# Cut and transpose handshakes recounted in tiles, with a finer-grained start-up for the first batch

A Trainium2 kernel in raw Bass, reviewed for correctness before it was run.

## The reference

~~~python
import numpy as np
import jax
import jax.numpy as jnp
def _softmax(x, axis=-1):
    return jax.nn.softmax(x, axis=axis)
def _gelu(x):
    return jax.nn.gelu(x, approximate=True)
def _silu(x):
    return jax.nn.silu(x)
def _sigmoid(x):
    return jax.nn.sigmoid(x)
def _layernorm(x, axis=-1, eps=1e-05):
    m = jnp.mean(x, axis=axis, keepdims=True)
    v = jnp.var(x, axis=axis, keepdims=True)
    return (x - m) / jnp.sqrt(v + eps)
def _scatter_add(tgt, idx, src, axis=0):
    return tgt.at[idx].add(src)
def _segment_sum(src, seg, n):
    return jax.ops.segment_sum(src, seg, n)
kernel_name = 'mk_cond_resid_d1_seqx_r2_9d988c'
def setup_inputs(seed: int=0):
    np.random.seed(seed)
    _w = jnp.asarray
    def _rec_inputs():
        import jax
        import jax.numpy as jnp
        _rk = jax.random.key(seed)
        x = -0.0001546 + 1 * jax.random.normal(jax.random.fold_in(_rk, 1), (32, 512, 512), jnp.float32)
        _lenS = 512 - jax.random.randint(jax.random.fold_in(_rk, 7), (32,), 0, max(1, 512 // 4) + 1, jnp.int32)
        _lenS2 = 512 - jax.random.randint(jax.random.fold_in(_rk, 8), (32,), 0, max(1, 512 // 4) + 1, jnp.int32)
        itok_B_1_98 = jax.random.randint(jax.random.fold_in(_rk, 11), (32,), 1, 99, jnp.int32)
        return (x, itok_B_1_98)
    x, itok_B_1_98 = _rec_inputs()
    def _L0_cond_setup():
        import jax, jax.numpy as jnp
        import numpy as np
        B = 128
        D = 512
        K = 100
        key = jax.random.key(seed)
        kx, kt, ks = jax.random.split(key, 3)
        x = jax.random.normal(kx, (B, D, D), dtype=jnp.float32)
        T = jax.random.normal(kt, (K, D, D), dtype=jnp.float32)
        fwd_steps = jax.random.randint(ks, (B,), 1, K + 1, dtype=jnp.int64)
        return {'x': x, 'fwd_steps': fwd_steps, 'T': T}
    _L0_cond_all = _L0_cond_setup()
    _L0_cond_in = {k: v for k, v in _L0_cond_all.items() if k in ('T',)}
    del _L0_cond_all
    return {'x': x, 'itok_B_1_98': itok_B_1_98, 'L0_cond_T': _L0_cond_in['T']}
def reference(x, itok_B_1_98, L0_cond_T):
    import jax
    import jax.numpy as jnp
    def _L0_cond_ref(x, fwd_steps, T):
        import jax, jax.numpy as jnp
        import numpy as np
        B = 128
        D = 512
        K = 100
        Tb = T[fwd_steps - 1]
        return jnp.einsum('bij,bjk->bik', Tb, x)
    x = x + _L0_cond_ref(x, itok_B_1_98, L0_cond_T)
    return x
_drawn_inputs = setup_inputs
def setup_inputs(seed=0):
    import zlib
    import numpy as np
    out = dict(_drawn_inputs(seed))
    spreads = {}
    factors = {}
    for name, (base, spread) in spreads.items():
        noise = np.random.default_rng([zlib.crc32(name.encode()), seed]).standard_normal(out[name].shape)
        drawn = base * np.exp(spread * noise) if base else spread * noise
        out[name] = jnp.asarray(drawn.astype(out[name].dtype))
    for name, factor in factors.items():
        out[name] = (out[name] * factor).astype(out[name].dtype)
    return out
~~~

## The kernel before

This version passed the check below.

~~~python
import concourse.bass as bass
from concourse import mybir
from contextlib import ExitStack
P = 128
BLOCK = 32
QUADS = P // BLOCK
SLOTS = 4
CUTS = 2
PAIR = 2
SP_QUADS, ACT_QUADS = (0, 1), (2, 3)
def gathered_matmul_residual(nc: bass.Bass, x: bass.AP, itok: bass.AP, table: bass.AP, out: bass.AP):
    fp32 = mybir.dt.float32
    fp32r = mybir.dt.float32r
    int32 = mybir.dt.int32
    ALU = mybir.AluOpType
    B, D, N = x.shape
    K = table.shape[0]
    TILES = D // P
    PAIRS = TILES // PAIR
    ROWS = D // BLOCK
    COLS = D // QUADS
    LOOPS = B // SLOTS
    LOADED = 16 * QUADS
    assert D % P == 0 and N * 4 == 2048 and TILES == QUADS and B % SLOTS == 0 and SLOTS % CUTS == 0 and LOOPS > 1
    x_quads = x.rearrange("b (a c r) n -> b a r c n", a=QUADS, r=BLOCK)
    out_quads = out.rearrange("b (a c r) n -> b a r c n", a=QUADS, r=BLOCK)
    table_quads = table.rearrange("k (i s) (a j) -> k a s i j", s=BLOCK, a=QUADS)
    with ExitStack() as ctx:
        def sb(name, shape, dt):
            return ctx.enter_context(nc.sbuf_tensor(name, shape, dt))
        def sem(name):
            return ctx.enter_context(nc.semaphore(name))
        x_in = [sb(f"x_in{s}", [P, TILES, N], fp32) for s in range(SLOTS)]
        t_in = [sb(f"t_in{s}", [P, ROWS, COLS], fp32) for s in range(SLOTS)]
        y_out = [sb(f"y_out{s}", [P, TILES, N], fp32) for s in range(SLOTS)]
        t_t = sb("t_t", [P, TILES, D], fp32)
        x_high = [sb(f"x_high{s}", [P, TILES, N], fp32r) for s in range(CUTS)]
        x_low = [sb(f"x_low{s}", [P, TILES, N], fp32r) for s in range(CUTS)]
        t_high = [sb(f"t_high{s}", [P, TILES, D], fp32r) for s in range(CUTS)]
        t_low = [sb(f"t_low{s}", [P, TILES, D], fp32r) for s in range(CUTS)]
        token = sb("token", [1, B], int32)
        shifted = sb("shifted", [1, B], fp32)
        wrap = sb("wrap", [1, B], fp32)
        wrapped = sb("wrapped", [1, B], fp32)
        row = sb("row", [1, B], int32)
        y_sum = [ctx.enter_context(nc.psum_tensor(f"y_sum{s}", [P, TILES, N], fp32)) for s in range(CUTS)]
        token_loaded = sem("token_loaded")
        shifted_ready = sem("shifted_ready")
        wrap_ready = sem("wrap_ready")
        wrapped_ready = sem("wrapped_ready")
        row_ready = sem("row_ready")
        x_loaded = [sem(f"x_loaded{s}") for s in range(SLOTS)]
        t_loaded = [sem(f"t_loaded{s}") for s in range(SLOTS)]
        y_stored = [sem(f"y_stored{s}") for s in range(SLOTS)]
        t_t_ready = sem("t_t_ready")
        t_high_ready = sem("t_high_ready")
        t_low_ready = sem("t_low_ready")
        x_high_ready = sem("x_high_ready")
        x_low_ready = sem("x_low_ready")
        product_ready = sem("product_ready")
        y_ready = sem("y_ready")
        block = ctx.enter_context(nc.Block())
        def load_x(queue, quads, b, s):
            for a in quads:
                queue.dma_start(x_in[s][a * BLOCK:(a + 1) * BLOCK], x_quads[b, a]).then_inc(x_loaded[s], 16)
        def rows_of(queue, g):
            _, matrices = nc.values_load_multi_w_load_instructions(
                row[0:1, bass.ds(g * SLOTS, SLOTS)], engines=(queue.engine,), min_val=0, max_val=K - 1)
            return matrices
        def load_t(queue, quads, k, s):
            for a in quads:
                queue.dma_start(t_in[s][a * BLOCK:(a + 1) * BLOCK], table_quads[k, a]).then_inc(t_loaded[s], 16)
        def store_y(queue, quads, b, s):
            for a in quads:
                queue.dma_start(out_quads[b, a], y_out[s][a * BLOCK:(a + 1) * BLOCK]).then_inc(y_stored[s], 16)
        def first_loads(queue, quads):
            load_x(queue, quads, 0, 0)
            queue.wait_ge(row_ready, 1)
            matrices = rows_of(queue, 0)
            load_t(queue, quads, matrices[0], 0)
            return matrices
        def more_first_loads(queue, quads, s, matrices):
            load_t(queue, quads, matrices[s], s)
            load_x(queue, quads, s, s)
        def reload_t(queue, quads, r, s, matrices):
            queue.wait_ge(t_t_ready, (r + 1) * PAIRS)
            load_t(queue, quads, matrices[s], s)
        def store_and_reload_x(queue, quads, r, s, reload):
            queue.wait_ge(y_ready, (r + 1 + CUTS) * TILES)
            store_y(queue, quads, r, s)
            if reload:
                load_x(queue, quads, r + SLOTS, s)
        def store_last(queue, quads):
            for m in range(TILES):
                queue.wait_ge(y_ready, (B - 1 + CUTS) * TILES + m + 1)
                for a in quads:
                    queue.dma_start(out_quads[B - 1, a][:, m], y_out[SLOTS - 1][a * BLOCK:(a + 1) * BLOCK, m]
                                    ).then_inc(y_stored[SLOTS - 1], 16)
        @block.sync
        def _(sp):
            sp.dma_start(token[:], itok.rearrange("(o b) -> o b", o=1)).then_inc(token_loaded, 16)
            matrices = first_loads(sp, SP_QUADS)
            for s in range(1, SLOTS):
                more_first_loads(sp, SP_QUADS, s, matrices)
            with sp.Fori(0, LOOPS - 1) as g:
                matrices = rows_of(sp, g + 1)
                for s in range(SLOTS):
                    reload_t(sp, SP_QUADS, g * SLOTS + s, s, matrices)
                    store_and_reload_x(sp, SP_QUADS, g * SLOTS + s, s, True)
            for s in range(SLOTS - 1):
                store_and_reload_x(sp, SP_QUADS, B - SLOTS + s, s, False)
            store_last(sp, SP_QUADS)
            for s in range(SLOTS - 1):
                sp.wait_ge(y_stored[s], LOADED * (1 + LOOPS))
            sp.wait_ge(y_stored[SLOTS - 1], LOADED * (LOOPS + TILES))
        @block.tensor
        def _(pe):
            def multiply(m, c, cut):
                low, high = [t[cut][:, c, m * P:(m + 1) * P] for t in (t_low, t_high)]
                bank = y_sum[cut][:, m]
                nc.tensor.matmul(bank, low, x_high[cut][:, c], start=(c == 0), stop=False)
                nc.tensor.matmul(bank, high, x_low[cut][:, c], start=False, stop=False)
                return nc.tensor.matmul(bank, high, x_high[cut][:, c], start=False, stop=(c == TILES - 1))
            def multiply_batch(r, cut):
                for c in range(TILES):
                    if c % PAIR == 0:
                        pe.wait_ge(t_low_ready, r * PAIRS + c // PAIR + 1)
                        pe.wait_ge(x_low_ready, r * PAIRS + c // PAIR + 1)
                    for m in range(TILES):
                        if c == 0 and m % PAIR == 0:
                            pe.wait_ge(y_ready, r * TILES + m + PAIR)
                        last = multiply(m, c, cut)
                        if c == TILES - 1:
                            last.then_inc(product_ready, 1)
            with pe.Fori(0, LOOPS - 1) as g:
                for s in range(SLOTS):
                    multiply_batch(g * SLOTS + s, s % CUTS)
            for s in range(SLOTS - 1):
                multiply_batch(B - SLOTS + s, s % CUTS)
            pe.wait_ge(t_low_ready, B * PAIRS)
            pe.wait_ge(x_low_ready, B * PAIRS)
            pe.wait_ge(y_ready, B * TILES)
            for m in range(TILES):
                for c in range(TILES):
                    last = multiply(m, c, (B - 1) % CUTS)
                last.then_inc(product_ready, 1)
        @block.scalar
        def _(act):
            def cut_high(g, s, between=lambda: None):
                def of_t(h):
                    tiles = slice(h * PAIR, (h + 1) * PAIR)
                    act.wait_ge(t_t_ready, (g * SLOTS + s) * PAIRS + h + 1)
                    nc.scalar.copy(t_high[s % CUTS][:, tiles], t_t[:, tiles]).then_inc(t_high_ready, 1)
                of_t(0)
                act.wait_ge(x_loaded[s], LOADED * (g + 1))
                for h in range(PAIRS):
                    tiles = slice(h * PAIR, (h + 1) * PAIR)
                    nc.scalar.copy(x_high[s % CUTS][:, tiles], x_in[s][:, tiles]).then_inc(x_high_ready, 1)
                between()
                for h in range(1, PAIRS):
                    of_t(h)
            matrices = first_loads(act, ACT_QUADS)
            cut_high(0, 0, lambda: more_first_loads(act, ACT_QUADS, 1, matrices))
            cut_high(0, 1, lambda: more_first_loads(act, ACT_QUADS, 2, matrices))
            more_first_loads(act, ACT_QUADS, 3, matrices)
            with act.Fori(0, LOOPS - 1) as g:
                matrices = rows_of(act, g + 1)
                for s in range(SLOTS):
                    r = g * SLOTS + s
                    act.wait_ge(product_ready, (r + 1) * TILES)
                    cut_high(g + (s + CUTS) // SLOTS, (s + CUTS) % SLOTS,
                             lambda: reload_t(act, ACT_QUADS, r, s, matrices))
                    store_and_reload_x(act, ACT_QUADS, r, s, True)
            for s in range(SLOTS - 1):
                if s + CUTS < SLOTS:
                    act.wait_ge(product_ready, (B - SLOTS + s + 1) * TILES)
                    cut_high(LOOPS - 1, s + CUTS)
                store_and_reload_x(act, ACT_QUADS, B - SLOTS + s, s, False)
            store_last(act, ACT_QUADS)
        @block.gpsimd
        def _(pool):
            def cut_low_x(b, s):
                for h in range(PAIRS):
                    tiles = slice(h * PAIR, (h + 1) * PAIR)
                    pool.wait_ge(x_high_ready, b * PAIRS + h + 1)
                    nc.gpsimd.tensor_tensor(x_low[s % CUTS][:, tiles], x_in[s][:, tiles],
                                            x_high[s % CUTS][:, tiles].bitcast(fp32), ALU.subtract).then_inc(x_low_ready, 1)
            with pool.Fori(0, LOOPS) as g:
                for s in range(SLOTS):
                    cut_low_x(g * SLOTS + s, s)
        @block.vector
        def _(dve):
            dve.sem_inc(y_ready, CUTS * TILES)
            for s in range(SLOTS):
                dve.sem_inc(y_stored[s], LOADED)
            dve.wait_ge(token_loaded, 16)
            nc.vector.tensor_scalar(shifted[:], token[:], -1.0, None, ALU.add).then_inc(shifted_ready, 1)
            dve.wait_ge(shifted_ready, 1)
            nc.vector.tensor_scalar(wrap[:], shifted[:], 0.0, float(K), ALU.is_lt, ALU.mult).then_inc(wrap_ready, 1)
            dve.wait_ge(wrap_ready, 1)
            nc.vector.tensor_tensor(wrapped[:], shifted[:], wrap[:], ALU.add).then_inc(wrapped_ready, 1)
            dve.wait_ge(wrapped_ready, 1)
            nc.vector.tensor_scalar(row[:], wrapped[:], 0.0, float(K - 1), ALU.max, ALU.min).then_inc(row_ready, 1)
            def transpose(b, s, h, overwrites=True):
                if overwrites:
                    dve.wait_ge(t_low_ready, (b - 1) * PAIRS + h + 1)
                for c in range(h * PAIR, (h + 1) * PAIR):
                    last = nc.vector.transpose(
                        t_t[:, c].rearrange("p (m a s) -> p a m s", a=QUADS, s=BLOCK),
                        t_in[s][:, :, c * BLOCK:(c + 1) * BLOCK].rearrange("p (a m) r -> p a m r", a=QUADS))
                last.then_inc(t_t_ready, 1)
            def cut_low_t(b, s, h):
                tiles = slice(h * PAIR, (h + 1) * PAIR)
                dve.wait_ge(t_high_ready, b * PAIRS + h + 1)
                nc.vector.tensor_tensor(t_low[s % CUTS][:, tiles], t_t[:, tiles],
                                        t_high[s % CUTS][:, tiles].bitcast(fp32), ALU.subtract).then_inc(t_low_ready, 1)
            def add_x(r, s, m, tiles):
                dve.wait_ge(product_ready, r * TILES + m + tiles)
                nc.vector.tensor_tensor(y_out[s][:, m:m + tiles], y_sum[s % CUTS][:, m:m + tiles],
                                        x_in[s][:, m:m + tiles], ALU.add).then_inc(y_ready, tiles)
            def step(g, s, ahead):
                r = g * SLOTS + s
                b, b_g, b_s = r + CUTS, g + (s + CUTS) // SLOTS, (s + CUTS) % SLOTS
                if ahead:
                    dve.wait_ge(t_loaded[b_s], LOADED * (b_g + 1))
                for h in range(PAIRS):
                    if ahead:
                        transpose(b, b_s, h)
                    if h == 0:
                        dve.wait_ge(y_stored[s], LOADED * (g + 1))
                    add_x(r, s, h * PAIR, PAIR)
                    if ahead:
                        cut_low_t(b, b_s, h)
            for s in range(CUTS):
                dve.wait_ge(t_loaded[s], LOADED)
                for h in range(PAIRS):
                    transpose(s, s, h, overwrites=s > 0)
                for h in range(PAIRS):
                    cut_low_t(s, s, h)
            with dve.Fori(0, LOOPS - 1) as g:
                for s in range(SLOTS):
                    step(g, s, True)
            for s in range(SLOTS - 1):
                step(LOOPS - 1, s, s + CUTS < SLOTS)
            dve.wait_ge(y_stored[SLOTS - 1], LOADED * LOOPS)
            for m in range(TILES):
                add_x(B - 1, SLOTS - 1, m, 1)
_INS = ["x", "itok_B_1_98", "L0_cond_T"]
def kernel(**inputs):
    import numpy as _np
    import concourse.bacc as _bacc
    from concourse import mybir as _mybir
    from concourse.bass_utils import run_bass_kernel_spmd as _run
    nc = _bacc.Bacc("TRN2", target_bir_lowering=False, num_devices=1)
    arrays, args = {}, []
    for name in _INS:
        a = _np.ascontiguousarray(inputs[name])
        arrays[f"in_{name}"] = a
        args.append(nc.dram_tensor(f"in_{name}", a.shape, _mybir.dt.from_np(a.dtype), kind="ExternalInput").ap())
    out = nc.dram_tensor("out", inputs["x"].shape, _mybir.dt.float32, kind="ExternalOutput").ap()
    gathered_matmul_residual(nc, *args, out)
    return _run(nc, [arrays], core_ids=[0]).results[0]["out"]
~~~

## The change

The five semaphores linking the table transpose, the high/low cuts and the matmuls now count single 128-row tiles instead of pairs, so one count serves steps of one tile or two. The first batch uses single-tile steps: each transposed tile is cut high on ScalarE, cut low on VectorE and passed to TensorE while the next tile is transposed. ScalarE cuts the first x before it needs the table, and the loads for slot 1 are issued between the small copies. Later batches keep their pair-sized instructions.

~~~diff
--- before.py
+++ after.py
@@ -15,9 +15,8 @@
     ALU = mybir.AluOpType
     B, D, N = x.shape
     K = table.shape[0]
     TILES = D // P
-    PAIRS = TILES // PAIR
     ROWS = D // BLOCK
     COLS = D // QUADS
     LOOPS = B // SLOTS
     LOADED = 16 * QUADS
@@ -82,9 +81,9 @@
         def more_first_loads(queue, quads, s, matrices):
             load_t(queue, quads, matrices[s], s)
             load_x(queue, quads, s, s)
         def reload_t(queue, quads, r, s, matrices):
-            queue.wait_ge(t_t_ready, (r + 1) * PAIRS)
+            queue.wait_ge(t_t_ready, (r + 1) * TILES)
             load_t(queue, quads, matrices[s], s)
         def store_and_reload_x(queue, quads, r, s, reload):
             queue.wait_ge(y_ready, (r + 1 + CUTS) * TILES)
             store_y(queue, quads, r, s)
@@ -122,11 +121,11 @@
                 nc.tensor.matmul(bank, high, x_low[cut][:, c], start=False, stop=False)
                 return nc.tensor.matmul(bank, high, x_high[cut][:, c], start=False, stop=(c == TILES - 1))
             def multiply_batch(r, cut):
                 for c in range(TILES):
+                    pe.wait_ge(t_low_ready, r * TILES + c + 1)
                     if c % PAIR == 0:
-                        pe.wait_ge(t_low_ready, r * PAIRS + c // PAIR + 1)
-                        pe.wait_ge(x_low_ready, r * PAIRS + c // PAIR + 1)
+                        pe.wait_ge(x_low_ready, r * TILES + c + PAIR)
                     for m in range(TILES):
                         if c == 0 and m % PAIR == 0:
                             pe.wait_ge(y_ready, r * TILES + m + PAIR)
                         last = multiply(m, c, cut)
@@ -136,32 +135,37 @@
                 for s in range(SLOTS):
                     multiply_batch(g * SLOTS + s, s % CUTS)
             for s in range(SLOTS - 1):
                 multiply_batch(B - SLOTS + s, s % CUTS)
-            pe.wait_ge(t_low_ready, B * PAIRS)
-            pe.wait_ge(x_low_ready, B * PAIRS)
+            pe.wait_ge(t_low_ready, B * TILES)
+            pe.wait_ge(x_low_ready, B * TILES)
             pe.wait_ge(y_ready, B * TILES)
             for m in range(TILES):
                 for c in range(TILES):
                     last = multiply(m, c, (B - 1) % CUTS)
                 last.then_inc(product_ready, 1)
         @block.scalar
         def _(act):
+            def cut_high_t(b, s, c, tiles):
+                act.wait_ge(t_t_ready, b * TILES + c + tiles)
+                nc.scalar.copy(t_high[s % CUTS][:, c:c + tiles], t_t[:, c:c + tiles]).then_inc(t_high_ready, tiles)
+            def cut_high_x(g, s):
+                act.wait_ge(x_loaded[s], LOADED * (g + 1))
+                for c in range(0, TILES, PAIR):
+                    nc.scalar.copy(x_high[s % CUTS][:, c:c + PAIR], x_in[s][:, c:c + PAIR]).then_inc(x_high_ready, PAIR)
             def cut_high(g, s, between=lambda: None):
-                def of_t(h):
-                    tiles = slice(h * PAIR, (h + 1) * PAIR)
-                    act.wait_ge(t_t_ready, (g * SLOTS + s) * PAIRS + h + 1)
-                    nc.scalar.copy(t_high[s % CUTS][:, tiles], t_t[:, tiles]).then_inc(t_high_ready, 1)
-                of_t(0)
-                act.wait_ge(x_loaded[s], LOADED * (g + 1))
-                for h in range(PAIRS):
-                    tiles = slice(h * PAIR, (h + 1) * PAIR)
-                    nc.scalar.copy(x_high[s % CUTS][:, tiles], x_in[s][:, tiles]).then_inc(x_high_ready, 1)
+                cut_high_t(g * SLOTS + s, s, 0, PAIR)
+                cut_high_x(g, s)
                 between()
-                for h in range(1, PAIRS):
-                    of_t(h)
+                cut_high_t(g * SLOTS + s, s, PAIR, PAIR)
             matrices = first_loads(act, ACT_QUADS)
-            cut_high(0, 0, lambda: more_first_loads(act, ACT_QUADS, 1, matrices))
+            cut_high_x(0, 0)
+            cut_high_t(0, 0, 0, 1)
+            load_t(act, ACT_QUADS, matrices[1], 1)
+            cut_high_t(0, 0, 1, 1)
+            load_x(act, ACT_QUADS, 1, 1)
+            for c in range(2, TILES):
+                cut_high_t(0, 0, c, 1)
             cut_high(0, 1, lambda: more_first_loads(act, ACT_QUADS, 2, matrices))
             more_first_loads(act, ACT_QUADS, 3, matrices)
             with act.Fori(0, LOOPS - 1) as g:
                 matrices = rows_of(act, g + 1)
@@ -179,13 +183,13 @@
             store_last(act, ACT_QUADS)
         @block.gpsimd
         def _(pool):
             def cut_low_x(b, s):
-                for h in range(PAIRS):
-                    tiles = slice(h * PAIR, (h + 1) * PAIR)
-                    pool.wait_ge(x_high_ready, b * PAIRS + h + 1)
-                    nc.gpsimd.tensor_tensor(x_low[s % CUTS][:, tiles], x_in[s][:, tiles],
-                                            x_high[s % CUTS][:, tiles].bitcast(fp32), ALU.subtract).then_inc(x_low_ready, 1)
+                for c in range(0, TILES, PAIR):
+                    tiles = slice(c, c + PAIR)
+                    pool.wait_ge(x_high_ready, b * TILES + c + PAIR)
+                    nc.gpsimd.tensor_tensor(x_low[s % CUTS][:, tiles], x_in[s][:, tiles], x_high[s % CUTS][:, tiles].bitcast(fp32),
+                                            ALU.subtract).then_inc(x_low_ready, PAIR)
             with pool.Fori(0, LOOPS) as g:
                 for s in range(SLOTS):
                     cut_low_x(g * SLOTS + s, s)
         @block.vector
@@ -200,21 +204,21 @@
             dve.wait_ge(wrap_ready, 1)
             nc.vector.tensor_tensor(wrapped[:], shifted[:], wrap[:], ALU.add).then_inc(wrapped_ready, 1)
             dve.wait_ge(wrapped_ready, 1)
             nc.vector.tensor_scalar(row[:], wrapped[:], 0.0, float(K - 1), ALU.max, ALU.min).then_inc(row_ready, 1)
-            def transpose(b, s, h, overwrites=True):
+            def transpose(b, s, c, tiles, overwrites=True):
                 if overwrites:
-                    dve.wait_ge(t_low_ready, (b - 1) * PAIRS + h + 1)
-                for c in range(h * PAIR, (h + 1) * PAIR):
-                    last = nc.vector.transpose(
+                    dve.wait_ge(t_low_ready, (b - 1) * TILES + c + tiles)
+                for c in range(c, c + tiles):
+                    nc.vector.transpose(
                         t_t[:, c].rearrange("p (m a s) -> p a m s", a=QUADS, s=BLOCK),
-                        t_in[s][:, :, c * BLOCK:(c + 1) * BLOCK].rearrange("p (a m) r -> p a m r", a=QUADS))
-                last.then_inc(t_t_ready, 1)
-            def cut_low_t(b, s, h):
-                tiles = slice(h * PAIR, (h + 1) * PAIR)
-                dve.wait_ge(t_high_ready, b * PAIRS + h + 1)
-                nc.vector.tensor_tensor(t_low[s % CUTS][:, tiles], t_t[:, tiles],
-                                        t_high[s % CUTS][:, tiles].bitcast(fp32), ALU.subtract).then_inc(t_low_ready, 1)
+                        t_in[s][:, :, c * BLOCK:(c + 1) * BLOCK].rearrange("p (a m) r -> p a m r", a=QUADS)
+                    ).then_inc(t_t_ready, 1)
+            def cut_low_t(b, s, c, tiles):
+                dve.wait_ge(t_high_ready, b * TILES + c + tiles)
+                nc.vector.tensor_tensor(t_low[s % CUTS][:, c:c + tiles], t_t[:, c:c + tiles],
+                                        t_high[s % CUTS][:, c:c + tiles].bitcast(fp32), ALU.subtract
+                                        ).then_inc(t_low_ready, tiles)
             def add_x(r, s, m, tiles):
                 dve.wait_ge(product_ready, r * TILES + m + tiles)
                 nc.vector.tensor_tensor(y_out[s][:, m:m + tiles], y_sum[s % CUTS][:, m:m + tiles],
                                         x_in[s][:, m:m + tiles], ALU.add).then_inc(y_ready, tiles)
@@ -222,22 +226,27 @@
                 r = g * SLOTS + s
                 b, b_g, b_s = r + CUTS, g + (s + CUTS) // SLOTS, (s + CUTS) % SLOTS
                 if ahead:
                     dve.wait_ge(t_loaded[b_s], LOADED * (b_g + 1))
-                for h in range(PAIRS):
+                for c in range(0, TILES, PAIR):
                     if ahead:
-                        transpose(b, b_s, h)
-                    if h == 0:
+                        transpose(b, b_s, c, PAIR)
+                    if c == 0:
                         dve.wait_ge(y_stored[s], LOADED * (g + 1))
-                    add_x(r, s, h * PAIR, PAIR)
+                    add_x(r, s, c, PAIR)
                     if ahead:
-                        cut_low_t(b, b_s, h)
-            for s in range(CUTS):
-                dve.wait_ge(t_loaded[s], LOADED)
-                for h in range(PAIRS):
-                    transpose(s, s, h, overwrites=s > 0)
-                for h in range(PAIRS):
-                    cut_low_t(s, s, h)
+                        cut_low_t(b, b_s, c, PAIR)
+            dve.wait_ge(t_loaded[0], LOADED)
+            for c in range(TILES):
+                transpose(0, 0, c, 1, overwrites=False)
+                if c > 0:
+                    cut_low_t(0, 0, c - 1, 1)
+            cut_low_t(0, 0, TILES - 1, 1)
+            dve.wait_ge(t_loaded[1], LOADED)
+            for c in range(0, TILES, PAIR):
+                transpose(1, 1, c, PAIR)
+            for c in range(0, TILES, PAIR):
+                cut_low_t(1, 1, c, PAIR)
             with dve.Fori(0, LOOPS - 1) as g:
                 for s in range(SLOTS):
                     step(g, s, True)
             for s in range(SLOTS - 1):
~~~

## The check

The check is the build for the chip, then a run in the instruction-level simulator with its race detector on. The run must end, and the outputs must be finite and agree with the reference within bounds. The ways it can end:

A. it passes
B. a data race: two accesses to the same memory (SBUF, PSUM or DRAM) that nothing orders, a PSUM bank conflict among them
C. a semaphore race: a wait that different increments can meet, or an increment or clear that is not ordered with a wait and can change what the wait sees
D. deadlock or hang: instructions wait on each other for ever, whether the build finds the cycle, the simulator stops, or the run times out
E. NaN or inf turns up in an output or on the way
F. wrong values: finite, but they differ from the reference by more than the check allows
G. a read of memory that was never written or still holds another tile's data, or an access out of bounds
H. the build refuses the kernel: no space, an operand or instruction that the hardware rules do not allow, or a check of the builder such as low-precision accumulation
I. the chip stops the program with an error

## The review, before the run

With these shapes B=32, TILES=4, PAIR=2, SLOTS=4, CUTS=2, LOOPS=8 and LOADED=64.

**Count totals.**
- `t_t_ready` gains 1 on every transpose, so 4 per batch.
- `t_high_ready` gains `tiles`: four 1s for batch 0, then 2+2.
- `t_low_ready` follows the same pattern.
- `x_high_ready` and `x_low_ready` gain 2+2 per batch.
- All five reach 128 = `B * TILES`, which is what the last PE waits ask. No use of the deleted `PAIRS` remains.

**Batch 0 chain.** DVE transposes tile 0 (`t_t_ready`=1), then tile 1 (2), then `cut_low_t(0, 0, 0, 1)` waits for `t_high_ready` ≥ 1. ACT runs `cut_high_x(0, 0)`, which needs only `x_loaded[0]` ≥ 64 from loads already issued. It then runs `cut_high_t(0, 0, 0, 1)` on `t_t_ready` ≥ 1. Tiles 1 to 3 repeat this at 2, 3 and 4, and neither engine waits on later work of the other.

**Slot 1 loads.** ACT issues `load_t(act, ACT_QUADS, matrices[1], 1)` after the tile 0 copy and `load_x` after tile 1. DVE asks for `t_loaded[1]` only after batch 0's last low cut, which needs `t_high_ready` ≥ 4. ACT reaches that without waiting on slot 1. Both halves of the quads are still loaded exactly once.

**Batch 1.** `transpose(1, 1, 0, PAIR)` waits for `t_low_ready` ≥ 2 and the second pair for ≥ 4, both already met. ACT waits for `t_t_ready` ≥ 6 and 8; DVE waits for `t_high_ready` ≥ 6 and 8. Both transposes precede both low cuts, so ACT's second wait closes.

**Steady state, batch 2.** The transpose waits for `t_low_ready` ≥ 6 and 8, ACT for `t_t_ready` ≥ 10 and 12, and DVE for `t_high_ready` ≥ 10 and 12. ACT's `product_ready` ≥ 4 comes from PE on batch 0, which needs only batch 0's cuts. No cycle.

**`t_t` reuse.** `(b - 1) * TILES + c + tiles` proves the low cut of those tiles finished, and that cut itself waited for ACT's copy. Both readers are done before the overwrite.

**Same-engine read after write on DVE.** The Trainium skill's VectorE page says the pipeline flush does not make this safe. Here `cut_low_t` waits on `t_high_ready`, which follows ACT's wait on that tile's transpose, so a semaphore chain covers it.

**`t_in` reload.** `(r + 1) * TILES` is the fourth transpose of batch r. All increments come from one in-order engine, so no other increment can satisfy the wait.

**PE reads.** `r * TILES + c + 1` covers tile c. After batch 0 the count steps by 2, so odd targets are crossed rather than hit, which a ≥ wait permits. `x_low_ready` ≥ `r * TILES + c + PAIR` on even c covers c and c+1. `t_high` and `x_high` are covered transitively.

**Cut buffer reuse.** ACT rewrites `t_high` and `x_high` for batch r+2 after `product_ready` ≥ `(r + 1) * TILES`. The low writers wait on counts raised after that. Safe.

**PSUM, `y_out`, `x_in`.** The `y_ready`, `product_ready` and `y_stored` formulas are untouched. PE's `r*4+m+2` still matches 8 initial counts plus batch r−2's additions.

**Python and operands.** `for c in range(c, c + tiles)` builds the range before rebinding `c`, and the wait above it uses the original value. Single-tile slices are `[128, 1, 512]`, and the arithmetic is unchanged.

**Builder.** Increments by 2 are now placed on ACT and Pool instructions. The passing version already used `then_inc(y_ready, tiles)` with 2 on DVE, so the form is accepted. PE has more register-valued waits, but only four distinct values per batch.

The least trusted place is the batch 0 to batch 1 handover, where one-tile steps meet pair steps. The values 2, 4, 6 and 8 line up there.

Chances: A 93%, B 2%, C 1.5%, D 1.5%, E 0.3%, F 0.7%, G 0.3%, H 0.5%, I 0.2%.

Forecast: A

## The result

The version passed the check.

## Why

The change does two things: it rescales five counters from pairs to tiles, and it reorders the first batch. Both halves keep every wait reachable and every reuse ordered. Here B=32, TILES=4, PAIR=2, SLOTS=4, CUTS=2.

**Units.** Producers add exactly the tiles they finish: `.then_inc(t_t_ready, 1)` per transpose, `.then_inc(t_high_ready, tiles)`, `.then_inc(t_low_ready, tiles)`, `.then_inc(x_high_ready, PAIR)` and `.then_inc(x_low_ready, PAIR)`. Each total is 4 per batch and 128 at the end, which `pe.wait_ge(t_low_ready, B * TILES)` and its `x_low_ready` twin ask for. Had `x_high_ready` kept an increment of 1, it could have reached at most 64 against waits up to 128, and Pool could never finish.

**Table slot reload.** `queue.wait_ge(t_t_ready, (r + 1) * TILES)` is the fourth transpose of batch r. Left at `(r + 1) * PAIRS`, the wait for batch 0 would have passed at 2. The DMA could then overwrite `t_in` before the last two transposes had read it.

**First batch.** In code order, ACT runs `cut_high_x(0, 0)`, then `cut_high_t(0, 0, 0, 1)`, the slot 1 `load_t`, tile 1, `load_x`, and tiles 2 and 3. DVE transposes tile c and then cuts low tile c − 1, with the last low cut after its loop. ACT waits for `t_t_ready` at 1, 2, 3, 4; DVE waits for `t_high_ready` at 1, 2, 3, 4. Each awaited transpose stands before DVE's matching wait. `cut_high_x` depends only on x loads that both queues issue before they wait for `row_ready`. Without `cut_low_t(0, 0, TILES - 1, 1)`, `t_low_ready` would have stopped at 3, and DVE's own second batch 1 transpose pair, which asks for 4, would have blocked.

**`t_t`, held once.** `dve.wait_ge(t_low_ready, (b - 1) * TILES + c + tiles)` guards each overwrite. The low cut it counts had waited for ACT's copy of the same tiles, so both readers are finished. The one unguarded case, `overwrites=False`, is batch 0, where `t_t` holds nothing yet.

**Pair waits over single increments.** ACT's pair copy waits for `b * TILES + c + tiles`. Only DVE raises `t_t_ready`, in order, so that count means both transposes are done.

**PE.** The wait `r * TILES + c + 1` covers tile c. Where counts rise by 2, odd targets are passed over, which a ≥ wait allows. `x_low_ready` is asked at `r * TILES + c + PAIR` on even c.

**Cut buffers.** ACT still waits for `product_ready` ≥ `(r + 1) * TILES` before overwriting the cuts of batch r. The low cuts for the new batch follow from ACT's counts.

**Python.** In `for c in range(c, c + tiles)` the range is built before `c` is rebound, and the wait above uses the old value.

The pass covers the whole program at once. No run isolates any of these lines, the slips above were not run, and no timing is shown, so any start-up gain is unsettled.

## On a chip

The pass does not show that the finer first batch is faster on a chip, since no timing from either version is shown. The ordering rests on the code's explicit semaphore waits. That includes the DVE read after its own write, which the Trainium skill's VectorE page says the pipeline flush alone does not make safe on silicon.

## The review in hindsight

The forecast of A was right. Two steps decided it: totalling all five counters to 128 with `x_high_ready` and `x_low_ready` included, and walking ACT and DVE through batch 0 and into the pair-sized steps at 2, 4, 6 and 8. The `t_t` point was also properly closed, because it showed that the low cut's count implies that ACT's copy is done.

Two arguments under "Builder" were thinner than the rest. Increments of 2 on ACT and Pool were accepted because DVE already used one, which is an inference across engines. The remark on PE's "four distinct values per batch" gave no limit to compare with, and the PE loop body holds four batches, so a trip has sixteen `t_low_ready` targets. The pass shows that neither mattered here.

## What to carry to other kernels

When a semaphore's unit changes, list every increment and every wait on it, including reload guards and final drains, and check that the per-batch sum and the last target agree. When steps of different sizes share one counter that one in-order engine raises, check the handover with real numbers and confirm that waits are ≥. When two engines hand tiles back and forth, write both instruction orders out and check that each awaited producer stands before its engine's own matching wait.
